# A change to a kernel

A Trainium2 kernel in Tile. Each change is traced through the code before it is run; then its result is given, and at the end why.

## The inputs

The reference program's inputs, by name, type and shape:

~~~text
x: float32 [8, 2048, 256]
adj: int32 [2048, 2048]
L0_gnn_Wq: float32 [256, 256]
L0_gnn_bq: float32 [256]
L0_gnn_Wk: float32 [256, 256]
L0_gnn_bk: float32 [256]
L0_gnn_Wv: float32 [256, 256]
L0_gnn_bv: float32 [256]
L0_gnn_Wo: float32 [256, 256]
L0_gnn_bo: float32 [256]
L0_gnn_gamma: float32 [256]
L0_gnn_beta: float32 [256]
L1_gnn_W: float32 [256, 256]
L1_gnn_a: float32 [128]
~~~

## The kernel

This version passes the check below. Parts that the changes do not touch are left out, as marked.

~~~python
from contextlib import ExitStack
import concourse.bass as bass
import concourse.tile as tile
from concourse import mybir
from concourse.masks import make_identity
from concourse._compat import with_exitstack
F32 = mybir.dt.float32
BF16 = mybir.dt.bfloat16
I32 = mybir.dt.int32
FP8 = mybir.dt.float8e5
AF = mybir.ActivationFunctionType
ALU = mybir.AluOpType
PSUM = bass.MemoryType.PSUM
P = 128
EPS = 1e-5
GONE = -float(2**53)
NEG_MAX = -3.0e38
EDGE = 80.0
FULL = 57344.0
def bcast(ap, axis, n):
    ap = ap.unsqueeze(axis)
    shape = list(ap.shape)
    shape[axis] = n
    return ap.broadcast_to(shape)
def mean_rstd(nc, small, mv, n, tag):
    rstd = small.tile([P, n], F32, tag=tag, name=tag)
    nc.vector.tensor_scalar(rstd, mv[:, :, 1], EPS, None, ALU.add)
    nc.scalar.activation(rstd, rstd, AF.Sqrt)
    nc.vector.reciprocal(rstd, rstd)
    return rstd
def row_stats(nc, small, mv, row):
    st = small.tile([P, 6], F32, tag="st", name="st")
    nc.vector.bn_stats(st, row)
    nc.vector.bn_aggr(mv, st)
# ... lines 35 to 37 left out
):
    nc = tc.nc
    B, N, F = x.shape
    H = 4
    DH = F // H
    QB = 512
    HALF = 2 * QB
    NQB = N // QB
    NKT = N // P
    NCH = N // 256
    NT = QB // P
    FC = F // P
    const = ctx.enter_context(tc.tile_pool(name="const_l", bufs=1))
    big = ctx.enter_context(tc.tile_pool(name="big", bufs=2))
    small = ctx.enter_context(tc.tile_pool(name="small", bufs=2))
    ctx.enter_context(tc.manual_schedule())
    first_layer = ctx.enter_context(ExitStack())
    weights_of = first_layer.enter_context(tc.tile_pool(name="first_e", bufs=10))
    psum = first_layer.enter_context(tc.tile_pool(name="first_psum", bufs=1, space=PSUM))
    rest = []
    def pair(dtype=F32):
        n = QB if dtype == F32 else 2 * QB
        return psum.tile([P, 2, n], dtype, tag="big", name="big", bufs=3)
    def banks(name):
        return [psum.tile([P, QB], F32, tag=f"both{k}", name=name) for k in range(2)]
    def aux(dtype=F32):
        return rest[0][:, 1, :] if rest else pair(dtype)[:, 0, :]
    def heads_tile(name, tag, bufs=2):
        return big.tile([P, 2, QB], F32, tag=tag, name=name, bufs=bufs)
    def load(rows, blk, queue=nc.sync):
        xb = big.tile([P, NT, F], F32, tag="x", name="x", bufs=3)
        queue.dma_start(xb, rows[blk * QB : (blk + 1) * QB, :].rearrange("(t p) f -> p t f", p=P))
        return xb
    def ahead(rows, queue):
        coming = load(rows, 0, queue)
        for blk in range(NQB):
            xb = coming
            if blk + 1 < NQB:
                coming = load(rows, blk + 1, queue)
            yield xb
    power = const.tile([P, 1], F32, tag="power", name="power")
    nc.vector.memset(power, -0.5)
    def norms():
        rstd = small.tile([P, NKT], F32, tag="rstd", name="rstd", bufs=3)
        off = small.tile([P, NKT], F32, tag="off", name="off", bufs=3)
        return rstd, off
    def roots(mv, rstd, off, of):
        nc.gpsimd.tensor_scalar(rstd[:, of], mv[:, of, 1], EPS, None, ALU.add)
        nc.gpsimd.tensor_tensor(rstd[:, of], rstd[:, of], power.broadcast_to([P, of.stop - of.start]), ALU.pow)
        nc.gpsimd.tensor_scalar(off[:, of], mv[:, of, 0], -1.0, None, ALU.mult)
        nc.gpsimd.tensor_tensor(off[:, of], off[:, of], rstd[:, of], ALU.mult)
    def normal(xb, blk, two, norm):
        rstd, off = norm
        hs = []
        for t in (2 * two, 2 * two + 1):
            n = blk * NT + t
            h = big.tile([P, F], F32, tag="h", name="h", bufs=3)
            nc.scalar.activation(
                h, xb[:, t, :], AF.Relu, scale=rstd[:, n : n + 1], bias=off[:, n : n + 1]
            )
            hs.append(h)
        return hs
    def narrow(to, lhsT, rhs, start, stop):
        for j in range(0, P, 32):
            nc.tensor.matmul(to[j : j + 32], lhsT[:, j : j + 32], rhs, start=start, stop=stop)
    def flip(to, tile):
        nc.tensor.transpose(to, tile, ident)
    def turn(hs, two, hT):
        ps = aux().rearrange("p (t c r) -> p c t r", t=2, c=FC)
        for u in range(2):
            for c in range(FC):
                flip(ps[:, c, u, :], hs[u][:, c * P : (c + 1) * P])
        nc.scalar.copy(
            hT[:, :, two * 256 : (two + 1) * 256].rearrange("p c (t r) -> p c t r", t=2), ps
        )
    def block_turned(xb, blk, norm, hT):
        hs = normal(xb, blk, 0, norm)
        yield True
        turn(hs, 0, hT)
        hs = normal(xb, blk, 1, norm)
        yield
        turn(hs, 1, hT)
        yield
# ... lines 121 to 136 left out
    def later(k=1):
        n = here[0]
        while here[0] < n + k:
            yield False
    def tick():
        moved = False
        for steps_of in list(quiet):
            got = next(steps_of, quiet)
            if got is quiet:
                quiet.remove(steps_of)
            moved = moved or got is not False
        return moved
    def advance(all_of=True, mask_first=False):
        moved = all_of and tick()
        for steps_of in sorted(aside, key=lambda steps_of: mask_first and steps_of is not all_limits):
            got = next(steps_of, aside)
            if got is aside:
                aside.remove(steps_of)
            moved = moved or got is not False
            if got is None:
                if here[0] < 0:
                    aside.append(aside.pop(aside.index(steps_of)))
                break
        return moved
    def drain(until=lambda: False):
        while not until() and advance():
            pass
    limit = const.tile([P, NQB, NKT, QB], FP8, tag="limit", name="limit")
    below = const.tile([P, NQB, 2 * NT], I32, tag="below", name="below")
    made = []
    identb = const.tile([P, P], BF16, tag="identb", name="identb")
    nc.vector.tensor_copy(identb, ident)
    ones = const.tile([P, 32], F32, tag="ones", name="ones")
    nc.vector.memset(ones, 1.0)
    adj_in = [big.tile([P, 1024], I32, tag="kv", name="adj_in", bufs=12) for _ in range(3)]
    masks = big.tile([P, 2, 1024], BF16, tag="kv", name="masks", bufs=12)
    def limits():
        parts = [(qb, t, half) for qb in range(NQB) for t in range(NT) for half in range(2)]
        def fetch(k):
            qb, t, half = parts[k]
            q0 = qb * QB + t * P
            raw = adj_in[k % 3]
            nc.sync.dma_start(raw, adj[q0 : q0 + P, half * 1024 : (half + 1) * 1024])
            return raw
        def cast(k):
            m = masks[:, k % 2, :]
            nc.scalar.copy(m, raws[k])
            qb, t, half = parts[k]
            nc.vector.tensor_reduce(
                below[:, qb, 2 * t + half : 2 * t + half + 1], raws[k], mybir.AxisListType.X, ALU.min
            )
            return m
        raws = [fetch(k) for k in range(3)]
        yield True
        m = cast(0)
        yield True
        for k, (qb, t, half) in enumerate(parts):
            if k + 3 < len(parts):
                raws.append(fetch(k + 3))
            ps = aux(BF16).rearrange("p (k q) -> p k q", q=P)
            for j in range(8):
                nc.tensor.transpose(ps[:, j, :], m[:, j * P : (j + 1) * P], identb)
            nc.vector.tensor_scalar(
                limit[:, qb, half * 8 : (half + 1) * 8, t * P : (t + 1) * P],
                ps, 0.0, 0.5, ALU.not_equal, ALU.subtract, saturate=False,
            )
            if k + 1 < len(parts):
                m = cast(k + 1)
            if (t, half) == (NT - 1, 1):
                made.append(qb)
            yield
            while here[0] < 0 and made:
                yield False
    qkv, norm_of = {}, {}
    TURN = (1, NCH - 2, 2 * NCH - 2, 3 * NCH + 1)
    def first_of(b):
        return (b - 1) * NQB * NCH
    def block(b, blk, xb, turned, qs, ks, vs):
        def due(*slots):
            return b == 0 or here[0] >= first_of(b) + slots[blk]
        while not due(*TURN):
            yield False
        hT = big.tile([P, FC, QB], F32, tag="hT", name="hT", bufs=1)
        yield from block_turned(xb, blk, norm_of[b], hT)
        turned.append(blk)
        while b == 1 and len(made) < NQB:
            yield False
        for name in ("qkv" if blk == 2 else "kvq"):
            while not due(*{
                "k": (0, 0, 3 * NCH - 1, 3 * NCH + 1),
                "v": (0, 0, 3 * NCH + 1, 3 * NCH + 3),
                "q": (NCH - 2, 2 * NCH - 2, 3 * NCH - 2, 4 * NCH - 2),
            }[name]):
                yield False
            if name == "v":
                r = big.tile([P, NT, F], F32, tag="kv", name="v", bufs=12)
                for two in range(NT // 2):
                    nc.scalar.copy(r[:, 2 * two : 2 * two + 2, :], sides(wT["v"], two, hT))
                    if two == 1:
                        vs.append(r)
                    yield
                continue
            if name == "q":
                r = big.tile([P, FC, QB], F32, tag="q", name="qT", bufs=4)
            else:
                r = big.tile([P, FC, QB], F32, tag="kv", name="kT", bufs=12)
            for oc in range(FC):
# ... lines 244 to 249 left out
                        start=(ic == 0),
                        stop=(ic == FC - 1),
                    )
                nc.scalar.activation(
                    r[:, oc, :], ps, AF.Identity, bias=bcol[name][:, oc : oc + 1], scale=PART[name]
                )
                if oc == FC - 1:
                    (qs if name == "q" else ks).append(r)
                yield
    def batch(b):
        qkv[b] = ([], [], [])
        rstd, off = norm_of[b] = norms()
        mv = small.tile([P, NKT, 2], F32, tag="mv", name="mv", bufs=1)
        ready, turned = [], []
        def slot():
            n = here[0]
            while b and here[0] < n + 1:
                yield False
        def statistics():
            for blk in range(NQB):
                while (
                    here[0] < first_of(b) + TURN[blk] - 2 or len(turned) < blk
                    if b
                    else blk > len(turned) + 1
                ):
                    yield False
                xb = load(x[b], blk)
                yield True
                yield from slot()
                for t in range(NT):
                    row_stats(nc, small, mv[:, blk * NT + t, :], xb[:, t, :])
                roots(mv, rstd, off, slice(blk * NT, (blk + 1) * NT))
                yield from slot()
                ready.append(xb)
        quiet.append(statistics())
        for blk in range(NQB):
            while len(ready) <= blk:
                yield False
            yield from block(b, blk, ready[blk], turned, *qkv[b])
    first_batch, all_limits = batch(0), limits()
    next(first_batch)
    for _ in range(2):
        next(quiet[0])
    PART = {"q": 0.5 / EDGE, "k": 1.0}
    wT = {}
    for name, w in (("q", Wq), ("k", Wk), ("v", Wv), ("o", Wo)):
        raw = big.tile([P, FC, F], F32, tag="c", name="w_raw")
        nc.sync.dma_start(raw, w.rearrange("(c p) f -> p c f", p=P))
        if name == "k":
            next(all_limits)
        if name == "o":
            got = big.tile([P, FC, F], F32, tag="c", name="w_halves")
            for oc in range(FC):
                nc.vector.tensor_copy(
                    got[:, oc, :].rearrange("p (s h d) -> p h s d", s=2, h=H),
                    raw[:, oc, :].rearrange("p (h s d) -> p h s d", s=2, h=H),
                )
            raw = got
        wT[name] = const.tile([P, FC, F], F32, tag=f"w{name}", name=f"w{name}")
        for ic in range(FC):
            ps = aux()[:, :F]
            for oc in range(FC):
                nc.tensor.transpose(
                    ps[:, oc * P : (oc + 1) * P], raw[:, oc, ic * P : (ic + 1) * P], ident
                )
            nc.scalar.copy(wT[name][:, ic, :], ps)
    bcol = {}
    for name, v in (("q", bq), ("k", bk)):
        bcol[name] = const.tile([P, FC], F32, tag=f"b{name}", name=f"b{name}")
        nc.sync.dma_start(bcol[name], v.rearrange("(c p) -> p c", p=P))
    nc.scalar.mul(bcol["q"], bcol["q"], PART["q"])
    brow = {}
    for name, v in (("o", bo), ("gamma", gamma), ("beta", beta)):
        brow[name] = const.tile([P, F], F32, tag=f"r{name}", name=f"r{name}")
        nc.sync.dma_start(brow[name], v.partition_broadcast(P))
    bv_col = small.tile([P, 2], F32, tag="bv", name="bv", bufs=1)
    for s in range(2):
        for h in range(H):
            f0 = h * DH + 32 * s
            nc.sync.dma_start(bv_col[32 * h : 32 * h + 32, s : s + 1], bv[f0 : f0 + 32].unsqueeze(1))
    spread_bv = big.tile([P, 2, P], F32, tag="h", name="spread_bv", bufs=3)
    nc.vector.tensor_copy(spread_bv, bcast(bv_col, 2, P))
    def bias():
        ps = aux()[:, :F]
        for s in range(2):
            nc.tensor.matmul(
                ps, spread_bv[:, s, :], wT["o"][:, s, :], start=(s == 0), stop=(s == 1)
            )
        nc.vector.scalar_tensor_tensor(brow["o"], ps, float(NCH), brow["o"], ALU.mult, ALU.add)
        yield
    def scores(qb, kt, hp, qs, ks):
        ps = pair()
        for hh in range(2):
            own = slice(hh * DH, (hh + 1) * DH)
            nc.tensor.matmul(
                ps[:, hh, :],
                ks[kt // NT][own, hp, (kt % NT) * P : (kt % NT + 1) * P],
                qs[qb][own, hp, :],
                start=True,
                stop=True,
            )
        e = weights_of.tile([P, 2, QB], F32, tag="E", name="E")
        nc.vector.scalar_tensor_tensor(
            e, ps, -0.5, bcast(limit[:, qb, kt, :], 1, 2), ALU.max, ALU.min
        )
        return e
    def exponential(e):
        nc.scalar.activation(e, e, AF.Exp, scale=0.25 * EDGE)
    def weigh(kt, part, es, vs, both, first):
        for h in range(H):
            mine = slice(h * DH + 32 * part, h * DH + 32 * part + 32)
            nc.tensor.matmul(
                both[part][32 * h : 32 * h + 32, :],
                vs[kt // NT][:, kt % NT, mine],
                es[h // 2][:, h % 2, :],
                start=first,
                stop=not first,
            )
    def add_up(es, sums):
        for h in range(H):
            nc.tensor.matmul(
                sums[32 * h : 32 * h + 32, :], ones, es[h // 2][:, h % 2, :], start=True, stop=True
            )
    def divide(sums):
        s = big.tile([P, QB], F32, tag="s", name="s", bufs=1)
        nc.scalar.copy(s, sums)
        got = small.tile([P, 16], F32, tag="sum", name="sum")
        nc.sync.dma_start(got, s[0:P:32, :].rearrange("h (j i) -> h j i", i=16))
        return got
    def spread(got):
        nc.vector.reciprocal(got, got)
        held = dram.tile([H, QB], F32, tag="inv", name="inv", bufs=3)
        nc.sync.dma_start(held.rearrange("h (j i) -> (h j) i", i=16), got)
        r = big.tile([P, QB], F32, tag="r", name="r", bufs=1)
        for h in range(H):
            nc.sync.dma_start(r[32 * h : 32 * h + 32, :], held[h, :].partition_broadcast(32))
        return r
    def accumulate(acc, both, r, first):
        to = acc if first else heads_tile("c", "c")
        for part in range(2):
            nc.vector.tensor_tensor(to[:, part, :], both[part], r, ALU.mult)
        if not first:
            nc.gpsimd.tensor_tensor(acc, acc, to, ALU.add)
    def finish(b, qb, acc):
        rstd, off = norm_of[b]
        xb = load(x[b], qb)
        n = here[0]
        while here[0] < n + 1:
            yield False
        yield True
        o = big.tile([P, NT, F], F32, tag="o", name="o")
        for t in range(NT):
            i = qb * NT + t
            nc.scalar.activation(
                o[:, t, :], xb[:, t, :], AF.Relu, scale=rstd[:, i : i + 1], bias=off[:, i : i + 1]
            )
        nc.gpsimd.tensor_tensor(o, o, bcast(brow["o"], 1, NT), ALU.add)
        yield True
        while here[0] < n + 3:
            yield False
        mv = small.tile([P, NT, 2], F32, tag="mv2", name="mv2")
        for two in range(NT // 2):
            ps = aux().rearrange("p (t f) -> p t f", t=2)
            for u in range(2):
                t = 2 * two + u
                for part in range(2):
                    narrow(
                        ps[:, u, :],
                        acc[:, part, t * P : (t + 1) * P],
                        wT["o"][:, part, :],
                        start=(part == 0),
                        stop=(part == 1),
                    )
            mine = o[:, 2 * two : 2 * two + 2, :]
            nc.vector.tensor_tensor(mine, mine, ps, ALU.add)
        yield
        for t in range(NT):
            row_stats(nc, small, mv[:, t, :], o[:, t, :])
        rstd2 = small.tile([P, NT], F32, tag="rstd2", name="rstd2")
        off2 = small.tile([P, NT], F32, tag="off2", name="off2")
        roots(mv, rstd2, off2, slice(0, NT))
        yield from later()
        for t in range(NT):
            nc.scalar.activation(
                o[:, t, :], o[:, t, :], AF.Identity,
                scale=rstd2[:, t : t + 1], bias=off2[:, t : t + 1],
            )
        for k in range(3):
            if k == 1:
                xb = load(x[b], qb)
            yield from later()
            more = (bcast(brow["gamma"], 1, NT), bcast(brow["beta"], 1, NT), xb)[k]
            nc.gpsimd.tensor_tensor(o, o, more, ALU.add if k else ALU.mult)
        nc.gpsimd.dma_start(
# ... lines 444 to 450 left out
    moments = const.tile([P, B, NKT, 2], F32, tag="moments", name="moments")
    least = const.tile([P, B, H], F32, tag="least", name="least")
    spans = const.tile([P, B, 2 * H], F32, tag="spans", name="spans")
    def sources_of(W, a):
        w = const.tile([P, FC, F], F32, tag="wq", name="w")
        nc.sync.dma_start(w, W.rearrange("(c p) f -> p c f", p=P))
        a_sb = big.tile([P, 4, DH], F32, tag="h", name="a", bufs=3)[:, :2, :]
        nc.sync.dma_start(a_sb, a.rearrange("(s d) -> s d", s=2).partition_broadcast(P))
        yield True
        wa = const.tile([P, FC, 32], F32, tag="wa", name="wa")
        nc.gpsimd.memset(wa, 0.0)
        for ic in range(FC):
            for s in range(2):
                prod = big.tile([P, H, DH], F32, tag="h", name="prod", bufs=3)
# ... lines 465 to 472 left out
    def sources(held, h, **place):
        es = []
        for half in range(2):
            e = big.tile([P, HALF], F32, name="es", **place)
            nc.sync.dma_start(
                e,
                held[h, 2 * half : 2 * half + 2, :, :]
                .rearrange("b c p -> (b c p)")
                .partition_broadcast(P),
            )
            es.append(e)
        return es
    def preparation(b):
        w, wa = shared["w"], shared["wa"]
        rstd, off = norms()
        roots(moments[:, b], rstd, off, slice(0, NKT))
        norm = rstd, off
        yield True
        er = const.tile([P, NQB, P], F32, tag="wv", name="er")
        hTs = []
        for blk, xb in enumerate(ahead(x1[b], nc.sync if b else nc.gpsimd)):
            if blk == 0:
                yield from later(0 if b else 2)
                yield True
            hT = big.tile([P, FC, QB], F32, tag="kv", name="hT1", bufs=12)
# ... lines 498 to 508 left out
            nc.scalar.copy(er[:, blk, :], ps)
            hTs.append(hT)
            yield
        ends = small.tile([P, 2], F32, tag="ends", name="ends")
        nc.vector.tensor_reduce(ends[:, 0:1], er, mybir.AxisListType.XY, ALU.max)
        nc.vector.tensor_reduce(ends[:, 1:2], er, mybir.AxisListType.XY, ALU.min)
        held = dram.tile([2 * H, NQB, NT, P], F32, tag=f"er{b}", name=f"er{b}")
        for c in range(NT):
            nc.sync.dma_start(held[:, :, c, :], er[32 * c : 32 * c + 2 * H, :, :])
        bounds = dram.tile([P, 2], F32, tag=f"ends{b}", name=f"ends{b}")
        nc.sync.dma_start(bounds, ends)
        yield from later()
        gm = big.tile([P, P, 2], F32, tag="h", name="gm", bufs=3)
        nc.sync.dma_start(
            gm.rearrange("p k s -> p (k s)"), bounds.rearrange("k s -> (k s)").partition_broadcast(P)
        )
        for _ in range(3):
            yield True
        top = small.tile([P, 2 * H], F32, tag="top", name="top")
        low = small.tile([P, 2 * H], F32, tag="bottom", name="bottom")
        each = gm.rearrange("p (c k) s -> p s k c", k=32)
        nc.vector.tensor_reduce(top, each[:, 0, : 2 * H, :], mybir.AxisListType.X, ALU.max)
        nc.vector.tensor_reduce(low, each[:, 1, : 2 * H, :], mybir.AxisListType.X, ALU.min)
        off_s = small.tile([P, H], F32, tag="off_s", name="off_s")
        nc.scalar.activation(off_s, top[:, :H], AF.Copy, scale=-0.8)
        off_d = small.tile([P, H], F32, tag="off_d", name="off_d")
        nc.scalar.activation(off_d, top[:, H:], AF.Copy, scale=-1.0)
        nc.gpsimd.tensor_tensor(spans[:, b, :], top, low, ALU.subtract)
        nc.gpsimd.tensor_tensor(least[:, b, :], top[:, :H], low[:, H:], ALU.add)
        yield True
        ps = aux().rearrange("p (b k) -> p b k", k=P)
        for blk in range(NQB):
            flip(ps[:, blk, :], er[:, blk, :])
        ed = ps.rearrange("p b (c k) -> p (b c) k", k=32)[:, :, H : 2 * H]
        far = small.tile([P, NKT, H], F32, tag="far", name="far")
        nc.vector.scalar_tensor_tensor(far, ed, -0.8, bcast(off_s, 1, NKT), ALU.mult, ALU.add)
        logs = small.tile([P, NKT // 2, 2, H], F32, tag="logs", name="logs", bufs=1)
        nc.vector.tensor_tensor(
            logs.rearrange("p n s h -> p (n s) h"), ed, bcast(off_d, 1, NKT), ALU.add
        )
        yield
        quot = small.tile([P, NKT // 2, H], F32, tag="quot", name="quot")
        nc.gpsimd.tensor_tensor(quot, logs[:, :, 0, :], logs[:, :, 1, :], ALU.subtract)
        nc.scalar.activation(far, far, AF.Exp)
        share = small.tile([P, NKT // 2, 2, H], F32, tag="share", name="share")
# ... lines 554 to 557 left out
        if b == 0:
            following[0] = sources(held, 0, tag="q", bufs=4)
        while b == 0 and here[0] < (B - 1) * NQB * NCH + 3 * NCH + 4:
            yield False
        qn = []
        flat = share.rearrange("p n s h -> p (n s) h")
        for blk in range(NQB):
            q = big.tile([P, NT, F], F32, tag="kv", name="qn", bufs=12)
            for two in range(2):
# ... lines 567 to 574 left out
                if two == 1:
                    qn.append(q)
                if blk == NQB - 1 and two == 1:
                    shared[b] = qn, held, off_s, far, quot, flat
                yield
    def fill(qb):
        while here[0] < (B - 1) * NQB * NCH + qb * NCH + NCH - 1:
            yield False
        for two in range(NKT // 2):
            mine = limit[:, qb, 2 * two : 2 * two + 2, :]
            nc.scalar.activation(mine, mine, AF.Relu, scale=2.0 * FULL, saturate=False)
            yield True
    def last_batch():
        yield from batch(B - 1)
        yield from sources_of(W, a)
        yield from preparation(0)
    steps = [(b, qb, c) for b in range(B) for qb in range(NQB) for c in range(NCH)]
    aside += [first_batch, all_limits]
    for _ in range(6):
        advance()
    aside.append(bias())
    accs = {}
    def prepared(step):
        b, qb, c = step
        drain(lambda: qb in made and b in qkv and len(qkv[b][1]) > c // 2 and len(qkv[b][0]) > qb)
        qs, ks, _ = qkv[b]
        tiles = [[scores(qb, 2 * c + k, hp, qs, ks) for hp in range(2)] for k in range(2)]
        for e in tiles[0]:
            exponential(e)
        yield tiles
        for e in tiles[1]:
            exponential(e)
        added = []
        for hp in range(2):
            both = heads_tile("add", "add")
            nc.gpsimd.tensor_tensor(both, tiles[0][hp], tiles[1][hp], ALU.add)
            added.append(both)
        yield added
    weights = {}
    for n in range(-2, len(steps)):
        here[0] = n
        if n >= 0:
            b, qb, c = steps[n]
            if n == 0:
                aside.sort(key=lambda steps_of: steps_of is all_limits)
            b1 = 1 if n == 1 else b + 2 if (qb, c) == (NQB - 1, NCH - 2) else B
            if b1 < B:
                aside.append(batch(b1) if b1 + 1 < B else last_batch())
            if b == B - 1 and c == NCH - 2:
                aside.append(fill(qb))
            drain(lambda: len(qkv[b][2]) > c // 2)
            both = banks("both")
            def contexts(k):
                for part in range(2):
                    weigh(2 * c + k, part, weights[n][0][k], qkv[b][2], both, k == 0)
            contexts(0)
        if n < NQB * NCH or qb == NQB - 1 or qb == 0 and c < NCH // 2:
            advance(n < 0)
        coming = prepared(steps[n + 2]) if n + 2 < len(steps) else iter(())
        weights[n + 2] = [next(coming, None)]
        inside = -1 <= n < len(steps) - 1
        if inside:
            sums = pair()[:, 0, :]
            add_up(weights[n + 1][1], sums)
            got = divide(sums)
        weights[n + 2].append(next(coming, None))
        if n >= 0:
            contexts(1)
            if c == 0:
                accs[qb] = heads_tile("acc", "acc")
            accumulate(accs[qb], both, r, c == 0)
            weights.pop(n)
            if c == NCH - 1:
                quiet.append(finish(b, qb, accs[qb]))
        if inside:
            r = spread(got)
        advance(mask_first=0 <= n < NCH)
    inverse_most = const.tile([P, 4 * B], F32, tag="most", name="most")
    def nears(near, es, h, off_s):
        for half in range(2):
            nc.scalar.activation(
                near[:, 2 * half : 2 * half + 2, :].rearrange("p b q -> p (b q)"),
                es[half], AF.Exp, scale=0.8, bias=off_s[:, h : h + 1],
            )
    def clipped(jt, h, near, far, edge):
        e = second_e.tile([P, NQB, QB], F32, tag="e", name="e")
        for of in (slice(0, 2), slice(2, 4)) if edge else (slice(0, 4),):
            nc.vector.scalar_tensor_tensor(
                e[:, of, :], near[:, of, :], far[:, jt, h : h + 1], limit[:, of, jt, :],
                ALU.max, ALU.min,
            )
        return e
    def weigh_rows(jt, h, e, qn, acc):
        for part in range(2):
            own = slice(h * DH + 32 * part, h * DH + 32 * part + 32)
            for blk in range(NQB):
                nc.tensor.matmul(
                    acc[part][32 * blk : 32 * blk + 32, :],
                    qn[jt // NT][:, jt % NT, own],
                    e[:, blk, :],
                    start=(jt == 0),
                    stop=(jt == NKT - 1),
                )
    def add_up_rows(jt, blocks, for_sums, den, first, last):
        for blk in range(NQB):
            nc.tensor.matmul(
                den[32 * blk : 32 * blk + 32, :],
                for_sums[:, jt, :],
                blocks[blk],
                start=first,
                stop=last,
            )
    def column(to, h):
        return to[:, h * DH : (h + 1) * DH].rearrange("(n p) d -> p n d", p=P)
    def ending(k, cT, dT):
        b, h = passes[k]
        xs = big.tile([P, NKT, DH], F32, tag="acc", name="xh")
        nc.sync.dma_start(xs, column(x1[b], h))
        yield True
        ps = aux().rearrange("p (c k) -> p c k", c=NT)
        for c in range(NT):
            flip(ps[:, c, :], dT[:, c * P : (c + 1) * P])
        r = small.tile([P, NT, NQB], F32, tag="inverse", name="inverse")
        nc.vector.reciprocal(r, ps.rearrange("p c (b k) -> p c b k", k=32)[:, :, :, 0])
        nc.vector.tensor_reduce(
            inverse_most[:, k : k + 1], r.rearrange("p c b -> p (c b)"), mybir.AxisListType.X, ALU.max
        )
        yield
        z = big.tile([P, NQB, NT, DH], F32, tag="c", name="z")
# ... lines 704 to 714 left out
        low = big.tile([P, NQB, NT, DH], F32, tag="c", name="low")
        for half in range(2):
            of = slice(2 * half, 2 * half + 2)
            xh = xs[:, half * (NKT // 2) : (half + 1) * (NKT // 2), :].rearrange("p n d -> p (n d)")
            zh, lh = (i[:, of, :, :].rearrange("p b t d -> p (b t d)") for i in (z, low))
            nc.scalar.activation(lh, zh, AF.Relu, scale=-1.0)
            nc.scalar.activation(lh, lh, AF.Exp, scale=-1.0)
            nc.scalar.activation(zh, zh, AF.Relu)
            nc.scalar.activation(xh, xh, AF.Copy, bias=-1.0)
            yield True
            nc.gpsimd.tensor_tensor(zh, zh, lh, ALU.add)
            nc.gpsimd.tensor_tensor(xh, xh, zh, ALU.add)
            yield True
        nc.sync.dma_start(column(out[b], h), xs)
    LAG = 2
    SINGLE = (3, NKT // 2 - 1)
    first_layer.close()
    second_e = ctx.enter_context(tc.tile_pool(name="second_e", bufs=5))
    psum = ctx.enter_context(tc.tile_pool(name="second_psum", bufs=1, space=PSUM))
    near = psum.tile([P, NQB, QB], F32, tag="near", name="near")
    rest.append(psum.tile([P, 2, QB], F32, tag="rest", name="rest"))
    passes = [(b, h) for b in range(B) for h in range(H)]
    rounds = [(k, jt) for k in range(len(passes)) for jt in range(NKT)]
    drain(lambda: 0 in shared)
    def begun(k, jt):
        b, h = passes[k]
        if jt == 0:
            nears(near, following.pop(k), h, shared[b][2])
        return clipped(jt, h, near, shared[b][3], jt in (0, NKT - 1))
    ready = [begun(*rounds[0]), begun(*rounds[1])]
    due, ts, acc, den, before = [], None, None, None, None
    for s, (k, jt) in enumerate(rounds):
        here[0] = len(steps) + s // 4
        b, h = passes[k]
        qn, held, off_s, far, quot, share = shared[b]
        if s + 2 < len(rounds):
            ready.append(begun(*rounds[s + 2]))
        now = ready.pop(0)
        if jt == 0:
            acc = banks("acc1")
            for_sums = big.tile([P, NKT, 32], F32, tag="sr"[k % 2], name="for_sums", bufs=1)
            nc.scalar.copy(for_sums, bcast(share[:, :, h], 2, 32))
            if h == 0 and b + 1 < B:
                aside.append(preparation(b + 1))
        if jt == (2 if k % 4 < 3 else 8) and k + 1 < len(passes):
            b1, h1 = passes[k + 1]
            drain(lambda: b1 in shared)
            following[k + 1] = sources(shared[b1][1], h1, tag="add")
        weigh_rows(jt, h, now, qn, acc)
        m = jt // 2
        if m in SINGLE:
            due.append((s, jt, [now[:, blk, :] for blk in range(NQB)]))
        elif jt % 2 == 0:
            ts = []
            for half in range(2):
                t = heads_tile("t", "q", 4)
                nc.scalar.activation(
                    t, now[:, 2 * half : 2 * half + 2, :], AF.Copy, scale=quot[:, m, h : h + 1]
                )
                ts.append(t)
        else:
            for half in range(2):
                nc.gpsimd.tensor_tensor(
                    ts[half], ts[half], now[:, 2 * half : 2 * half + 2, :], ALU.add
                )
            due.append((s + LAG, jt, [ts[blk // 2][:, blk % 2, :] for blk in range(NQB)]))
        if jt == NKT - 1:
            cT = big.tile([P, 2, QB], F32, tag="hT", name="cT", bufs=1)
            for part in range(2):
                nc.scalar.copy(cT[:, part, :], acc[part])
        for entry in [entry for entry in due if entry[0] <= s]:
            due.remove(entry)
            _, j, blocks = entry
            if j == 1:
                den = rest[0][:, 0, :]
            add_up_rows(j, blocks, for_sums, den, j == 1, j == NKT - 1)
        if jt == NKT - 1:
            dT = const.tile([P, QB], F32, tag="wk", name="dT")
            nc.scalar.copy(dT, den)
            aside.insert(0, ending(k, cT, dT))
        if jt != NKT - 3:
            advance()
    drain()
    bad = small.tile([P, 4], F32, tag="bad", name="bad", bufs=1)
    worst = small.tile([P, 4], F32, tag="worst", name="worst", bufs=1)
    nc.vector.tensor_reduce(worst[:, 0:1], spans, mybir.AxisListType.XY, ALU.max)
    nc.vector.tensor_reduce(worst[:, 1:2], least, mybir.AxisListType.XY, ALU.min)
    nc.vector.tensor_reduce(worst[:, 2:3], inverse_most, mybir.AxisListType.X, ALU.max)
    lowest = small.tile([P, 1], I32, tag="lowest", name="lowest", bufs=1)
    nc.vector.tensor_reduce(lowest, below, mybir.AxisListType.XY, ALU.min)
    nc.vector.tensor_copy(worst[:, 3:4], lowest)
    for k, (bound, op) in enumerate(
        ((60.0, ALU.is_gt), (-12.0, ALU.is_lt), (1e26, ALU.is_gt), (0.0, ALU.is_lt))
    ):
        nc.vector.tensor_scalar(bad[:, k : k + 1], worst[:, k : k + 1], bound, None, op)
    ps = aux()
    nc.tensor.matmul(ps[:1, :4], ones[:, 0:1], bad, start=True, stop=True)
    total = small.tile([1, 1], F32, tag="total", name="total", bufs=1)
    nc.vector.tensor_reduce(total, ps[:1, :4], mybir.AxisListType.X, ALU.add)
    nc.vector.tensor_scalar(verdict, total, 0.0, None, ALU.is_gt)
@with_exitstack
def gat_layer(ctx, tc, x1, adj, W, a, out, ident):
    nc = tc.nc
    B, N, F = out.shape
    H = 4
    D = F // H
    BLK = 512
    NB = N // BLK
    NT = BLK // P
    NI = N // P
    FC = F // P
    const = ctx.enter_context(tc.tile_pool(name="a_const", bufs=1))
    rows = ctx.enter_context(tc.tile_pool(name="a_rows", bufs=5))
    wide = ctx.enter_context(tc.tile_pool(name="a_wide", bufs=3))
    work = ctx.enter_context(tc.tile_pool(name="a_work", bufs=2))
    small = ctx.enter_context(tc.tile_pool(name="a_small", bufs=4))
    ps_big = ctx.enter_context(tc.tile_pool(name="a_ps_big", bufs=2, space=PSUM))
    ps_pj = ctx.enter_context(tc.tile_pool(name="a_ps_pj", bufs=1, space=PSUM))
    ps_o = ctx.enter_context(tc.tile_pool(name="a_ps_o", bufs=2, space=PSUM))
    def load_x(b, blk):
        xb = rows.tile([P, NT, F], F32, tag="x", name="x")
        nc.sync.dma_start(
            xb, x1[b][blk * BLK : (blk + 1) * BLK, :].rearrange("(t p) f -> p t f", p=P)
        )
        return xb
    first = [load_x(0, blk) for blk in range(NB)]
    w_sb = const.tile([P, FC, F], F32, tag="w", name="w")
    nc.sync.dma_start(w_sb, W.rearrange("(c p) f -> p c f", p=P))
    a_src = const.tile([P, 2], F32, tag="a_src", name="a_src")
    nc.vector.memset(a_src, 0.0)
    a_col = const.tile([P, 1], F32, tag="a_col", name="a_col")
    for hh in range(2):
        own = slice(hh * D, (hh + 1) * D)
        nc.sync.dma_start(a_src[own, hh : hh + 1], a[:D].unsqueeze(1))
        nc.sync.dma_start(a_col[own, :], a[D:].unsqueeze(1))
    a_dst = const.tile([P, P], F32, tag="a_dst", name="a_dst")
    nc.vector.tensor_copy(a_dst, a_col.broadcast_to([P, P]))
    mask = []
    for i in range(NI):
        raw = wide.tile([P, N], I32, tag="wide", name="adj_in")
        nc.sync.dma_start(raw, adj[i * P : (i + 1) * P, :])
        m = const.tile([P, N], BF16, tag=f"mask{i}", name=f"mask{i}")
        nc.vector.tensor_scalar(m, raw, 0.0, GONE, ALU.is_le, ALU.mult)
        mask.append(m)
    def pj():
        return ps_pj.tile([P, 1024], F32, tag="pj", name="pj")
    def project(xb):
        mv = small.tile([P, NT, 2], F32, tag="mv", name="mv", bufs=2)
        for t in range(NT):
            row_stats(nc, small, mv[:, t, :], xb[:, t, :])
        rstd = mean_rstd(nc, small, mv, NT, "rstd")
        ps = pj().rearrange("p (c f) -> p c f", c=2)
        for t in range(NT):
            h = work.tile([P, F], F32, tag="h", name="h")
            nc.vector.tensor_scalar(h, xb[:, t, :], mv[:, t, 0:1], 0.0, ALU.subtract, ALU.max)
            nc.scalar.activation(h, h, AF.Copy, scale=rstd[:, t : t + 1])
            for c in range(FC):
                nc.tensor.transpose(
                    ps[:, c, t * P : (t + 1) * P], h[:, c * P : (c + 1) * P], ident
                )
        hT = work.tile([P, FC, BLK], F32, tag="hT", name="hT", bufs=1)
# ... lines 876 to 886 left out
        qn = rows.tile([P, NT, F], F32, tag="qn", name="qn", bufs=7)
# ... lines 888 to 898 left out
        qT = rows.tile([P, FC, BLK], F32, tag="qT", name="qT", bufs=4)
# ... lines 900 to 910 left out
        es = small.tile([P, NT, H], F32, tag="es", name="es", bufs=8)
        nc.vector.tensor_scalar(es, ps, 0.8, None, ALU.mult)
        return xb, qn, qT, es
    def destinations(h, blocks):
        own = slice((h % 2) * D, (h % 2 + 1) * D)
        ed = work.tile([P, N], F32, tag="ed", name="ed")
        ed02 = work.tile([P, N], F32, tag="ed02", name="ed02")
# ... lines 918 to 931 left out
    def attend(h, i, ed, ed02, blocks):
        es = blocks[i // NT][3]
        e = wide.tile([P, N], F32, tag="wide", name="e")
        nc.vector.scalar_tensor_tensor(
            e, ed, es[:, i % NT, h : h + 1], ed02, ALU.add, ALU.max
        )
        top = small.tile([P, 1], F32, tag="top", name="top")
        nc.vector.tensor_tensor_reduce(
            e, e, mask[i], 1.0, NEG_MAX, ALU.add, ALU.max, top
        )
        nc.vector.tensor_scalar(top, top, -1.0, None, ALU.mult)
        return e, top
    def exponentials(e, top):
        den = small.tile([P, 1], F32, tag="den", name="den")
        nc.scalar.activation(e, e, AF.Exp, bias=top, accum_out=den)
        return den
    def turn(e):
        eT = []
        for half in range(2):
            ps = ps_big.tile([P, 8, P], F32, tag="eT", name="eT_ps")
            for k in range(8):
                j = half * 8 + k
                nc.tensor.transpose(ps[:, k, :], e[:, j * P : (j + 1) * P], ident)
            t = wide.tile([P, 8, P], F32, tag="eT", name="eT")
            nc.scalar.copy(t, ps)
            eT.append(t)
        return eT
    def weigh(h, eT, blocks):
        ps = ps_o.tile([P, D], F32, tag="o", name="o_ps")
        for j in range(NI):
            nc.tensor.matmul(
                ps,
                eT[j // 8][:, j % 8, :],
                blocks[j // NT][1][:, j % NT, h * D : (h + 1) * D],
                start=(j == 0),
                stop=(j == NI - 1),
            )
        return ps
    def finish(b, h, i, ps, den, blocks):
        r = small.tile([P, 1], F32, tag="r", name="r")
        nc.vector.reciprocal(r, den)
        lo = small.tile([P, D], F32, tag="lo", name="lo", bufs=2)
        hi = small.tile([P, D], F32, tag="hi", name="hi", bufs=2)
# ... lines 975 to 1020 left out
):
    nc = tc.nc
    B, N, F = x.shape
    const = ctx.enter_context(tc.tile_pool(name="const", bufs=1))
    dram = ctx.enter_context(tc.tile_pool(name="dram", bufs=1, space=bass.MemoryType.DRAM))
    ident = const.tile([P, P], F32, tag="ident", name="ident")
    make_identity(nc, ident)
    x1 = [dram.tile([N, F], F32, tag=f"x1_{b}", name=f"x1_{b}") for b in range(B)]
    verdict = const.tile([1, 1], I32, tag="verdict", name="verdict")
# ... lines 1030 to 1032 left out
    with tc.If(nc.values_load(verdict, min_val=0, max_val=1) != 0):
        gat_layer(tc, x1, adj, W, a, out, ident)
_INS = [
# ... lines 1036 to 1038 left out
_OUTS = [((8, 2048, 256), "float32")]
def kernel(**inputs):
# ... lines 1041 to 1047 left out
    for name in _INS:
        v = _np.ascontiguousarray(inputs[name])
        arrays[f"in_{name}_dram"] = v
        args.append(
            nc.dram_tensor(
# ... lines 1053 to 1055 left out
    for i, (shape, dtype) in enumerate(_OUTS):
        dt = _mybir.dt.from_np(_np.dtype(dtype))
        args.append(nc.dram_tensor(f"out_{i}_dram", shape, dt, kind="ExternalOutput").ap())
# ... lines 1059 to 1064 left out
~~~

## The check

Each version is built for the chip and then run in the instruction-level simulator with its race detector on. The run must end, and the outputs must be finite and agree with the reference within bounds. A version can fail by a data race, a semaphore race, a deadlock, NaN or inf, wrong values, a read of memory that it has not written, or a refusal by the build. The simulator fills memory that was never written with NaN and refuses most reads of bytes that still belong to an earlier tile. Tile gives a tile its slot at its first write; tiles of one tag take their slots in the order in which the code first writes them, while other ready work may be reordered; a deadlock over slots is found when the kernel is built.

## Change 1, to the kernel above

~~~diff
--- before.py
+++ after.py
@@ -162,7 +162,7 @@
         while not until() and advance():
             pass
     limit = const.tile([P, NQB, NKT, QB], FP8, tag="limit", name="limit")
-    below = const.tile([P, NQB, 2 * NT], I32, tag="below", name="below")
+    below = const.tile([P, NQB, 2 * NT], F32, tag="below", name="below")
     made = []
     identb = const.tile([P, P], BF16, tag="identb", name="identb")
     nc.vector.tensor_copy(identb, ident)
@@ -171,7 +171,7 @@
     adj_in = [big.tile([P, 1024], I32, tag="kv", name="adj_in", bufs=12) for _ in range(3)]
     masks = big.tile([P, 2, 1024], BF16, tag="kv", name="masks", bufs=12)
     def limits():
-        parts = [(qb, t, half) for qb in range(NQB) for t in range(NT) for half in range(2)]
+        parts = [(qb, t, half) for qb in range(NQB) for half in range(2) for t in range(NT)]
         def fetch(k):
             qb, t, half = parts[k]
             q0 = qb * QB + t * P
@@ -180,11 +180,11 @@
             return raw
         def cast(k):
             m = masks[:, k % 2, :]
+            qb, t, half = parts[k]
+            nc.scalar.activation(
+                m, raws[k], AF.Relu, scale=-1.0, accum_out=below[:, qb, 2 * t + half : 2 * t + half + 1]
+            )
             nc.scalar.copy(m, raws[k])
-            qb, t, half = parts[k]
-            nc.vector.tensor_reduce(
-                below[:, qb, 2 * t + half : 2 * t + half + 1], raws[k], mybir.AxisListType.X, ALU.min
-            )
             return m
         raws = [fetch(k) for k in range(3)]
         yield True
@@ -202,8 +202,8 @@
             )
             if k + 1 < len(parts):
                 m = cast(k + 1)
-            if (t, half) == (NT - 1, 1):
-                made.append(qb)
+            if t == NT - 1:
+                made.append((qb, half))
             yield
             while here[0] < 0 and made:
                 yield False
@@ -219,7 +219,7 @@
         hT = big.tile([P, FC, QB], F32, tag="hT", name="hT", bufs=1)
         yield from block_turned(xb, blk, norm_of[b], hT)
         turned.append(blk)
-        while b == 1 and len(made) < NQB:
+        while b == 1 and len(made) < 2 * NQB:
             yield False
         for name in ("qkv" if blk == 2 else "kvq"):
             while not due(*{
@@ -292,11 +292,13 @@
         next(quiet[0])
     PART = {"q": 0.5 / EDGE, "k": 1.0}
     wT = {}
-    for name, w in (("q", Wq), ("k", Wk), ("v", Wv), ("o", Wo)):
-        raw = big.tile([P, FC, F], F32, tag="c", name="w_raw")
+    raws_of = {}
+    for name, w in (("k", Wk), ("v", Wv), ("q", Wq), ("o", Wo)):
+        raw = raws_of[name] = big.tile([P, FC, F], F32, tag="acc" if name in "kv" else "add", name="w_raw")
         nc.sync.dma_start(raw, w.rearrange("(c p) f -> p c f", p=P))
         if name == "k":
             next(all_limits)
+    for name, raw in raws_of.items():
         if name == "o":
             got = big.tile([P, FC, F], F32, tag="c", name="w_halves")
             for oc in range(FC):
@@ -316,17 +318,17 @@
     bcol = {}
     for name, v in (("q", bq), ("k", bk)):
         bcol[name] = const.tile([P, FC], F32, tag=f"b{name}", name=f"b{name}")
-        nc.sync.dma_start(bcol[name], v.rearrange("(c p) -> p c", p=P))
+        nc.gpsimd.dma_start(bcol[name], v.rearrange("(c p) -> p c", p=P))
     nc.scalar.mul(bcol["q"], bcol["q"], PART["q"])
     brow = {}
     for name, v in (("o", bo), ("gamma", gamma), ("beta", beta)):
         brow[name] = const.tile([P, F], F32, tag=f"r{name}", name=f"r{name}")
-        nc.sync.dma_start(brow[name], v.partition_broadcast(P))
+        nc.gpsimd.dma_start(brow[name], v.partition_broadcast(P))
     bv_col = small.tile([P, 2], F32, tag="bv", name="bv", bufs=1)
     for s in range(2):
         for h in range(H):
             f0 = h * DH + 32 * s
-            nc.sync.dma_start(bv_col[32 * h : 32 * h + 32, s : s + 1], bv[f0 : f0 + 32].unsqueeze(1))
+            nc.gpsimd.dma_start(bv_col[32 * h : 32 * h + 32, s : s + 1], bv[f0 : f0 + 32].unsqueeze(1))
     spread_bv = big.tile([P, 2, P], F32, tag="h", name="spread_bv", bufs=3)
     nc.vector.tensor_copy(spread_bv, bcast(bv_col, 2, P))
     def bias():
@@ -596,7 +598,7 @@
     accs = {}
     def prepared(step):
         b, qb, c = step
-        drain(lambda: qb in made and b in qkv and len(qkv[b][1]) > c // 2 and len(qkv[b][0]) > qb)
+        drain(lambda: (qb, c // (NCH // 2)) in made and b in qkv and len(qkv[b][1]) > c // 2 and len(qkv[b][0]) > qb)
         qs, ks, _ = qkv[b]
         tiles = [[scores(qb, 2 * c + k, hp, qs, ks) for hp in range(2)] for k in range(2)]
         for e in tiles[0]:
@@ -617,7 +619,7 @@
             b, qb, c = steps[n]
             if n == 0:
                 aside.sort(key=lambda steps_of: steps_of is all_limits)
-            b1 = 1 if n == 1 else b + 2 if (qb, c) == (NQB - 1, NCH - 2) else B
+            b1 = 1 if n == 5 else b + 2 if (qb, c) == (NQB - 1, NCH - 2) else B
             if b1 < B:
                 aside.append(batch(b1) if b1 + 1 < B else last_batch())
             if b == B - 1 and c == NCH - 2:
@@ -800,11 +802,9 @@
     nc.vector.tensor_reduce(worst[:, 0:1], spans, mybir.AxisListType.XY, ALU.max)
     nc.vector.tensor_reduce(worst[:, 1:2], least, mybir.AxisListType.XY, ALU.min)
     nc.vector.tensor_reduce(worst[:, 2:3], inverse_most, mybir.AxisListType.X, ALU.max)
-    lowest = small.tile([P, 1], I32, tag="lowest", name="lowest", bufs=1)
-    nc.vector.tensor_reduce(lowest, below, mybir.AxisListType.XY, ALU.min)
-    nc.vector.tensor_copy(worst[:, 3:4], lowest)
+    nc.vector.tensor_reduce(worst[:, 3:4], below, mybir.AxisListType.XY, ALU.max)
     for k, (bound, op) in enumerate(
-        ((60.0, ALU.is_gt), (-12.0, ALU.is_lt), (1e26, ALU.is_gt), (0.0, ALU.is_lt))
+        ((60.0, ALU.is_gt), (-12.0, ALU.is_lt), (1e26, ALU.is_gt), (0.0, ALU.is_gt))
     ):
         nc.vector.tensor_scalar(bad[:, k : k + 1], worst[:, k : k + 1], bound, None, op)
     ps = aux()
~~~

### Trace

1. The hunks, in order.
 - `below` changes from I32 to F32, const, 4*8 elements, the same 128 bytes per partition.
 - `parts` swaps its inner loops: half is outside, t inside.
 - `cast` gets a ScalarE Relu with `accum_out` into `below`, and loses the VectorE minimum.
 - `made` holds `(qb, half)`, appended at t == 3. Batch 1 waits for 8 entries.
 - The raw weights are all loaded first, in tags "acc" (k, v) and "add" (q, o), then transposed in a second loop.
 - The `bcol`, `brow` and `bv_col` loads move to the gpsimd queue.
 - `prepared` waits for `(qb, c // (NCH // 2))`.
 - Batch 1 is appended at n == 5 instead of n == 1.
 - The verdict takes the maximum of `below` and tests `is_gt` 0.

2. `cast` on its first call: k=0, part (0,0,0). The unpacking now stands above the use of qb, t and half, so the names are bound. The Relu reads `raws[0]` (int32) and writes `masks[:, 0, :]`, then `nc.scalar.copy` overwrites the same bytes. Could the transposes see the Relu values? Tile tracks both writes on the tile, and the Trainium skill (VectorE/ScalarE queues) gives ScalarE as strict FIFO; the later writer is the copy, on which the transposes depend. They read 0/1.

3. Is the ScalarE operand set legal? Int32 input with bf16 output was already used by the `nc.scalar.copy` here. The accumulator goes to an F32 `[P,1]` slice in SBUF. The skill page on the activation tables says that the accumulator adds the fp32 results along the free dimension, so the bf16 main output does not narrow the sum. Does it start from zero? `exponentials` takes a fresh `den` with `accum_out`, and `finish` takes its reciprocal to divide by it, so the output carries one instruction's sum.

4. Meaning of the verdict: relu(-x) is 0 for x >= 0 and positive for x < 0, so a sum over 1024 elements is positive exactly when an entry is negative. Indices: 2*t+half over t 0..3 and half 0..1 gives 0..7 for each of four qb, so all 32 words are written before the last `tensor_reduce`. Maximum and `is_gt` 0 replace minimum and `is_lt` 0. No negative entries give 0.0 or -0.0, neither above 0. The removed I32 `lowest` has no other reader printed.

5. The adj ring: trip k calls `fetch(k+3)` into `adj_in[k % 3]`, last read by `cast(k)`, emitted in the previous trip. k=0: slot 0 was read before the loop. k=15: fetch(18) goes to slot 0, read by cast(15) in trip 14. k=28: fetch(31) goes to slot 1; later trips fetch nothing. `cast(k+1)` writes the other half of `masks`, while the transposes of trip k read theirs. The two reads of one raw tile stay ahead of its refill. This holds.

6. Is a mask half complete when `scores` reads it? `scores` reads `limit[:, qb, kt, :]`, all 512 columns, kt = 2c+k. For c 0..3, kt is 0..7, which is half 0; c 4..7 give 8..15. `NCH` = 8, so c // 4 is that half. `(qb, half)` is appended after t = 0..3 have written all four column groups. First trip: parts 0..3 give (0,0). Last: parts 28..31 give (3,1). The key matches the bytes.

7. Can a drain stop with its condition unmet? `drain` ends when `advance` returns no movement. At n=-2, limits runs until (0,0) is in `made`, then yields False while `here[0] < 0`; steps 0 and 1 need only (0,0). `first_batch` has `due` true for b == 0 and goes on to k0 and q0, and the quiet statistics feed it. At n=0 the sleeping limits resumes.

8. The critical point is n=2, where `prepared(steps[4])` needs (0,1). The `mask_first` advances at n=0 and n=1 give parts 4 and 5 at least. The drain then meets `first_batch` before limits in `aside`; its None breaks each advance until it ends. Does that run out of slots? "kv": 3 adj_in + 1 masks + 4 kT + 4 v = 12, with bufs=12. "q": 4 of 4. "hT" is reused after each block's projections. "x" holds at most two of batch 0, because statistics waits on `blk > len(turned) + 1`. So `first_batch` can finish; the end counts as movement, and limits runs parts 6 and 7. The question closes with no stall.

9. PSUM in that early drain: `aux()` takes pairs of "big", three of two banks, each evacuated before the next yield. The open `both0`/`both1` groups use their own two banks, 6+2 = 8. The drain stands before the scores in `prepared`, so no score pair waits on it.

10. Batch 1 at n=5. It stands after all_limits in `aside`, whose None breaks the advance, so it starts only once limits is done. With two advances a step, about two parts a step, that is near n=14. Its statistics then take two slots, so block 0 is turned around n=17 and k, v, q follow by about n=21. It is needed first at n=30 (steps[32]: k0 and q0, due at 6). Block 1 lands near 25, block 2 near 29, block 3 soon after 30; k3 is first needed at n=36. No drain faces an unmet `due`.

11. Slots with the later batch 1: its k waits for `len(made) < 2 * NQB` to be false, and the eighth entry comes in the last trip, after every access of adj_in and masks. The four freed "kv" slots take k and v of blocks 0 and 1. Blocks 2 and 3 keep the old `due` numbers as lower bounds, and a delay lets earlier reads be emitted sooner than the reuse. "x": one statistics tile (guarded by `len(turned) < blk`), one tail of a finish at n=13..15 and one head of the next at 15, three of three. The internals of the partly omitted `block` text do not bear on this count.

12. Raw weights: k and v fill the two "acc" slots, q and o the two "add" slots, 2048 bytes each in slots of 4096. "c" then holds only `w_halves` at this point. The heads tiles of "add" and "acc" come after every weight transpose in code order, so Tile's releases precede them. `raws_of` keeps the k, v, q, o order, and `wT["o"]` exists before `bias` runs. `next(all_limits)` runs once, under name "k", and only fetches. No new tile is larger than its tag.

13. The gpsimd loads: plain F32 copies to SBUF with no transpose, which the DMA page of the Trainium skill allows on that queue. `nc.scalar.mul` on `bcol["q"]`, `spread_bv` and `brow["o"]` read tiles whose writers Tile tracks to the full completion count, so changing queues removes no wait. Every `bv_col` word is written: 4 heads by 2 sides of 32 partitions.

14. Weighing: no certain fault was met. The riskiest new access is the read of `limit` for half 1 at steps[4]; `drain(lambda: (qb, c // (NCH // 2)) in made ...)` closes it, with 12 "kv" slots enough for the early batch 0. The remaining doubt is a slot or schedule count around batch 1 and the builder's view of the accumulator form. The forecast is that the version passes.

Verdict before the run: it passes the check (chance of passing: 82 in 100).

### Result

The version deadlocked.

~~~text
DeadlockException: Deadlock detected!
Tile mv_3658 (needed by I-3992, InstBNStatsAggregate from kernel.py::34) is waiting for a slot of tag 'mv' (without tag= or offset=, a tile's tag is its name) of pool 'small' (bufs=1); all of that tag's slots are held by mv_2378.
Tile big_4066 (needed by I-4067, InstMatmult from kernel.py::346) is waiting for a slot of tag 'big' (without tag= or offset=, a tile's tag is its name) of pool 'first_psum' (bufs=3); all of that tag's slots are held by big_4051, big_4056, big_4061.
If the tiles on a line above must be live at the same time, raise bufs= for their tag or give some of them another tag.
  line 1059, in kernel: with _tile.TileContext(nc) as tc:
~~~

## Trying a fix

The `mv` line: a `bn_aggr` writing `mv_3658`, likely batch 2's, needs the only slot, held by `mv_2378`, likely batch 1's. The `big` line follows: VectorE stalls there, so three pairs, likely score pairs, stay unread. Batch 1 starts after `limits`. Changing `made` to halves puts only four parts before n=0, not eight; `limits` then runs its last part at n=16, not 14. Batch 1 turns block 2 around n=31 or 32, so its block 3 statistics come later, while batch 2's are let in at n=31 and write at n=32. The holder's last accesses thus follow the waiting write. A repair can order the batches; another `mv` slot would still let two batches' turns mix over `h`.

~~~diff
--- before.py
+++ after.py
@@ -269,5 +269,7 @@
             for blk in range(NQB):
                 while (
-                    here[0] < first_of(b) + TURN[blk] - 2 or len(turned) < blk
+                    here[0] < first_of(b) + TURN[blk] - 2
+                    or len(turned) < blk
+                    or len(qkv[b - 1][1]) < NQB
                     if b
                     else blk > len(turned) + 1
~~~

The fourth `ks` entry follows all four statistics and turns of a batch, so the next batch's `mv` write comes after the last use of the old one, and `h` is not contested. Batch 2's statistics then move to about n=36, and its k0 and q0 are due only at n=62, with drains to catch up. The risk is a late block or the three `x` slots; by count both hold, with thin margins. Chance of passing: 77 in 100.

The patched version passed the check.

The pass confirms that batch order was missing, but not the counted step numbers, nor the claim about a second slot, which no run tested. One number above is off by one: `slot` reads the counter only after the load's `yield True`, so batch 2, let in at n=31, first writes `mv` at n=33, not 32. The patch cures the fault with more order than `mv` needs: it waits for the fourth `ks` entry, although the last `roots` frees the tile. That gives up some overlap of two batches; the change itself stays. The patched version was not run on a chip.

## Why change 1 failed

A tile that successive batches share in one slot needs every access of the old batch to be able to run without an instruction that stands behind the new batch's first write on its engine, because a later instruction of the same in-order engine cannot release what an earlier one waits for.

That follows from slots given at first write together with `tc.manual_schedule()`, under which each engine issues its instructions in the order written. Before the change only timing protected it: the stronger mask drain before n=0 let batch 1 start early enough.

On a chip. The build stops while the instructions are being ordered, so no program exists and nothing reaches a chip.

The trace in hindsight. Step 11, "Slots with the later batch 1", counted "kv" and "x" but never `mv`, whose `bufs=1` is printed in `batch`. Step 10 closed with "No drain faces an unmet `due`" and treated that as the only schedule risk.

Its own numbers came within a few steps of the edge. With block 2 landing "near 29" and turned some steps before that, the guard `len(turned) < blk` puts the statistics of block 3 at about 27 or 28, and batch 2's are due by clock from 31, writing at 33. A slip of a few steps in "near n=14" closes that gap. Setting these side by side would have shown that no line orders them; the patched version adds one.

Step 8 also claimed that `first_batch` must end before parts 6 and 7 run. The first yield of `block_turned` is `yield True`, which does not break `advance` and lets `all_limits` advance in between, so first-batch work can remain and slow the masks. Step 6 checked that the new key matches the bytes; that first-batch work still left after n=2 takes advances from the masks was not weighed, which makes the "near n=14" of step 10 too firm.

To carry over. When a change delays a generator or relaxes a drain condition, compare, for every tag that successive batches share, each first write that needs a used slot with the last access of the tile that holds it; with `bufs=1` that is the next batch's first write against the previous batch's last access. A start set by a step counter does not order them if the previous batch's progress depends on something else.
